# A change to a kernel

A Trainium2 kernel in raw Bass. Each change is traced through the code before it is run; then its result is given, and at the end why.

## The inputs

The reference program's inputs, by name, type and shape:

~~~text
x: int32 [64, 128]
L0_tok_lora_down: float32 [8000, 16]
L0_tok_lora_up: float32 [16, 1024]
L0_attn_A_log: float32 [1024, 16]
L0_attn_D: float32 [1024]
L0_attn_x_proj_w: float32 [64, 1024]
L0_attn_dt_proj_w: float32 [1024, 32]
L0_attn_dt_proj_b: float32 [1024]
L0_ffn_weight: float32 [1024, 1024]
L0_ffn_bias: float32 [1024]
~~~

## The kernel

This version passes the check below. Parts that the changes do not touch are left out, as marked.

~~~python
import concourse.bass as bass
from concourse import mybir
from contextlib import ExitStack
FP32 = mybir.dt.float32
BF16 = mybir.dt.bfloat16
I32 = mybir.dt.int32
U32 = mybir.dt.uint32
ALU = mybir.AluOpType
ACT = mybir.ActivationFunctionType
AX = mybir.AxisListType
P = 128
BATCH, SEQ = 64, 128
VOCAB, RANK = 8000, 16
DIM = 1024
STATE = 16
DTR = 32
XP = DTR + 2 * STATE
KT = DIM // P
GB = 4
GROUPS = BATCH // GB
GT = GB * SEQ
HT = KT // 2
HD = HT * P
STACK = 6 * RANK
UNITS = STATE * 2
# ... lines 26 to 28 left out
MIN_NORMAL = 2.0 ** -6
ROUND = 1.5 * 2.0 ** 20
WEIGHT_PARTS = (0, 1, 2, 0, 1, 0)
W_X = 0
W_Z = W_X + DIM
W_H = W_Z + DIM
W_D = W_H + DIM
W_G = W_D + DIM
W_BC = W_G + RANK
# ... lines 38 to 59 stand in the diff
PLAN_FIRST = slot_plan(0, False, True)
PLAN = [slot_plan(0, True, True), slot_plan(1, True, True)]
PLAN_LAST = slot_plan(1, True, False)
N0 = len(PROLOGUE)
NG = len(PLAN[0]) + len(PLAN[1])
assert N0 % 2 == 0 and NG % 2 == 0 and UNITS % NP == 0 and UNITS % NH == 0 and UNITS % NDA == 0
def static(g, value):
    return isinstance(g, int) and g == value
def slot_at(g, h, kind, arg):
    if static(g, 0) and h == 0:
# ... lines 70 to 73 left out
def slot_no(g, h, kind, arg):
    return g * NG + (N0 - 2 + slot_at(g, h, kind, arg))
def slot_side(g, h, kind, arg):
    return slot_at(g, h, kind, arg) % 2
TAIL = slot_no(GROUPS - 1, 1, "S", UNITS - 1) + 1
def setup_stage(nc, d, s):
    with ExitStack() as ctx:
        sb = lambda name, shape, dt: ctx.enter_context(nc.sbuf_tensor(name, shape, dt))
        pb = lambda name, shape, dt: ctx.enter_context(nc.psum_tensor(name, shape, dt))
        sem = lambda name: ctx.enter_context(nc.semaphore(name))
# ... lines 84 to 94 left out
        part = sb("part", [RANK, 3, W_COLS], BF16)
# ... lines 96 to 100 left out
        ids_in, u_in, a_in, w_in, d_in = (sem(n) for n in ("ids_in", "u_in", "a_in", "w_in", "d_in"))
        ident_ok, zero_ok, uc_ok, uct_done, uct_ok = (sem(n) for n in ("ident_ok", "zero_ok", "uc_ok", "uct_done", "uct_ok"))
        m_done, m_ok, z_done, part_ok, stacked = (sem(n) for n in ("m_done", "m_ok", "z_done", "part_ok", "stacked"))
        a_exp, dve_chain = sem("a_exp"), sem("dve_chain")
        block = ctx.enter_context(nc.Block())
        @block.sync
        def _(sp):
            sp.dma_start(w16[:, W_H:W_H + DIM], d["lora_up"]).then_inc(u_in, 16)
            sp.dma_start(xpw[:, :, :], d["xp_wT"].rearrange("(k p) n -> p k n", p=P)).then_inc(w_in, 16)
            sp.dma_start(dtw[:, :], d["dt_wT"]).then_inc(w_in, 16)
            sp.dma_start(drow[:, :], d["D"].to_broadcast([RANK, DIM])).then_inc(d_in, 16)
            sp.dma_start(s["dtb"][:, :], d["dt_b"]).then_inc(d_in, 16)
            for i in range(3):
                sp.wait_ge(part_ok, i + 1)
                for c, which in enumerate(WEIGHT_PARTS):
                    if which == i:
                        sp.dma_start(s["wst"][c * RANK:(c + 1) * RANK, :], part[:, i, :]).then_inc(stacked, 16)
            sp.wait_ge(stacked, 16 * len(WEIGHT_PARTS))
            sp.wait_ge(d_in, 32)
# ... lines 120 to 132 left out
        def _(pe):
            pe.wait_ge(ident_ok, 1)
            pe.wait_ge(uc_ok, 1)
            for k in range(KT):
                last = nc.tensor.transpose(p_ut[:, k * RANK:(k + 1) * RANK], w16[:, W_X + k * P:W_X + (k + 1) * P],
                                           s["ident"][0:RANK, 0:RANK])
            last.then_inc(uct_done, 1)
# ... lines 140 to 145 left out
            for k in range(KT):
                last = nc.tensor.matmul(p_m[0:DTR, 0:RANK], xpw[:, k, 0:DTR], uct[:, k, :], start=k == 0, stop=k == KT - 1)
            last.then_inc(m_done, 1)
            pe.wait_ge(m_ok, 1)
            for j in range(2):
                last = nc.tensor.matmul(p_z[0:RANK, j * 512:(j + 1) * 512], mdt[:, :], dtw[:, j * 512:(j + 1) * 512],
                                        start=True, stop=True)
            last.then_inc(z_done, 1)
        @block.vector
        def _(dve):
            chain = [0]
            def link(ins):
                chain[0] += 1
                ins.then_inc(dve_chain, 1)
                dve.wait_ge(dve_chain, chain[0])
# ... lines 161 to 163 left out
            nc.vector.tensor_scalar(w16[:, W_X:W_X + DIM], w16[:, W_H:W_H + DIM], usum[:, 1:2], None, ALU.add).then_inc(uc_ok, 1)
            dve.wait_ge(uct_done, 1)
            nc.vector.tensor_copy(uct[:, :, :], p_ut[:, 0:KT * RANK].rearrange("p (k n) -> p k n", k=KT)).then_inc(uct_ok, 1)
# ... lines 167 to 181 left out
            nc.vector.tensor_copy(part[:, 0, :], w16[:, :]).then_inc(part_ok, 1)
            dve.wait_ge(part_ok, 1)
            link(nc.vector.tensor_tensor(rest[:, :], w16[:, :], part[:, 0, :], ALU.subtract))
            nc.vector.tensor_copy(part[:, 1, :], rest[:, :]).then_inc(part_ok, 1)
            dve.wait_ge(part_ok, 2)
            nc.vector.tensor_tensor(part[:, 2, :], rest[:, :], part[:, 1, :], ALU.subtract).then_inc(part_ok, 1)
def scan_stage(nc, d, s):
    with ExitStack() as ctx:
        sb = lambda name, shape, dt: ctx.enter_context(nc.sbuf_tensor(name, shape, dt))
        pb = lambda name, shape, dt: ctx.enter_context(nc.psum_tensor(name, shape, dt))
        sem = lambda name: ctx.enter_context(nc.semaphore(name))
# ... lines 193 to 203 left out
        idcur = sb("idcur", [P, GB], U32)
# ... lines 205 to 207 left out
        wexp = sb("wexp", [P, DIM], FP32)
        wrow = sb("wrow", [1, P], FP32)
        ones = sb("ones1", [1, P], FP32)
        bnext = sb("bnext", [P, GB, STATE], FP32)
        bcur = sb("bcur", [P, GB, STATE], FP32)
# ... lines 213 to 219 stand in the diff
        v = sb("v", [P, 2, GB, HD], FP32)
        da = sb("da", [P, NDA, 2, GT], FP32)
        hs = sb("hs", [P, NH, 2 * GT], FP32)
        ps = sb("ps", [P, NP, 2, GT], FP32)
        h2t = sb("h2t", [P, HT, GT], FP32)
        h2o = sb("h2o", [P, 2, 2, HD], FP32)
        slot = pb("slot", [P, 2, 2 * GT], FP32)
        yp = pb("yp", [P, HT, GT], FP32)
        names = ("da_ready v_ready slot_full slot_read p_ready r_done y_read est_ready gathered z_ready e_ready "
                 "sp_ready dt_ready var_ready bcur_ready h2_stored c_stored h2o_ready zero_ok").split()
        (da_ready, v_ready, slot_full, slot_read, p_ready, r_done, y_read, est_ready, gathered, z_ready, e_ready,
         sp_ready, dt_ready, var_ready, bcur_ready, h2_stored0, c_stored, h2o_ready, zero_ok) = (sem(n) for n in names)
        pool_chain, dve_chain, eg_ok, mhalf_ok, w_in, wmax_col, wmax_row, wmax_one, wmax_bc, ones_ok, wq_ok = (
# ... lines 233 to 239 stand in the diff
        ident, wst = s["ident"], s["wst"]
        CHAIN = 14
        wraw = [ring[:, :, :, :].rearrange("p a b c -> p (a b c)").rearrange("p (k n) -> p k n", n=DIM)
                for ring in (v, ps)]
        def prep_slot(g, h, kind, arg):
            if isinstance(g, int) and g < 0:
                return PROLOGUE.index((kind, arg)), PROLOGUE.index((kind, arg)) % 2
            return slot_no(g, h, kind, arg), slot_side(g, h, kind, arg)
        def jobs(h, u, last):
            got = PREP_AT[h].get(u, [])
            return [] if last and h == 1 else got
        def z_no(g, h, q):
            return q if isinstance(g, int) and g < 0 else g * 4 + (2 + 2 * h + q)
# ... lines 253 to 268 left out
        def _(sp):
            def c_job(g, ahead):
                no, _ = prep_slot(g, 1, "C", 0)
                sp.wait_ge(slot_read, no + 1)
                sp.dma_start(d["c"][bass.ds(ahead, 1), :, :].rearrange("o n t -> (o n) t"),
                             ct[:, :]).then_inc(c_stored, 16)
                sp.wait_ge(c_stored, ahead * 16 + 16)
                for c in range(4):
                    if not (isinstance(g, int) and g < 0):
                        sp.wait_ge(p_ready, unit_no(g, 1, 8 * c + 7) + 1)
                    sp.dma_start(cbc[:, 4 * c:4 * c + 4, :],
                                 d["c"][bass.ds(ahead, 1), 4 * c:4 * c + 4, :].rearrange("o n t -> o (n t)")
                                 .to_broadcast([P, 4 * GT])).then_inc(c_loaded[c], 16)
# ... lines 282 to 288 stand in the diff
                if not (isinstance(g, int) and g == 0):
                    h2_job(g, 0, g - 1, 1)
                h2_job(g, 1, g, 0)
                if not last:
                    c_job(g, g + 1)
            wv = d["ffn_wT"].rearrange("(a k p) n -> a p k n", p=P, a=2)
            for i in range(2):
                sp.dma_start(wraw[i], wv[i]).then_inc(w_in, 16)
            c_job(-1, 0)
            groups(nc.sync, body)
            h2_job(GROUPS, 0, GROUPS - 1, 1)
            for bp in range(2):
                sp.wait_ge(h2_stored[bp], 16 * 2 * GROUPS)
        @block.gpsimd
        def _(pool):
            def ids_job(ahead):
                nc.gpsimd.tensor_copy(idcur[:, :], s["idx"][:, bass.ds(ahead * GB, GB)]).then_inc(pool_chain, 1)
            def gather_job():
                for b in range(GB):
                    nc.gpsimd.indirect_dma_start(
                        out=eraw[:, b, :], out_offset=None, in_=d["lora_down"],
                        in_offset=bass.IndirectOffsetOnAxis(ap=idcur[:, b:b + 1], axis=0)).then_inc(gathered, 16)
            def split(src, i, ahead, c):
# ... lines 312 to 315 left out
                nc.gpsimd.tensor_tensor(view[:, :, 0:3, :], times(src, 3), unit(3), ALU.mult).then_inc(pool_chain, 1)
                pool.wait_ge(pool_chain, at + 1)
                nc.gpsimd.tensor_tensor(erest[:, :, :], src, view[:, :, 0, :], ALU.subtract).then_inc(pool_chain, 1)
                pool.wait_ge(pool_chain, at + 2)
                nc.gpsimd.tensor_tensor(view[:, :, 3:5, :], times(erest[:, :, :], 2), unit(2), ALU.mult).then_inc(pool_chain, 1)
                pool.wait_ge(pool_chain, at + 3)
                nc.gpsimd.tensor_tensor(view[:, :, 5, :], erest[:, :, :], view[:, :, 3, :], ALU.subtract).then_inc(est_ready, 1)
                pool.wait_ge(est_ready, ahead * 2 + (i + 1))
            def split_job(ahead):
                pool.wait_ge(gathered, ahead * (16 * GB) + 16 * GB)
                split(eraw[:, :, :], 0, ahead, 1)
            def rstd_job(ahead):
# ... lines 328 to 331 left out
                nc.gpsimd.tensor_tensor(var[:, 2, :], var[:, 1, :], var[:, 1, :], ALU.mult).then_inc(pool_chain, 1)
                pool.wait_ge(pool_chain, at + 2)
                nc.gpsimd.tensor_tensor(var[:, 3, :], var[:, 2, :], var[:, 0, :], ALU.mult).then_inc(pool_chain, 1)
                pool.wait_ge(pool_chain, at + 3)
                nc.gpsimd.tensor_tensor(var[:, 2, :], var[:, 3, :], mhalf[:, :], ALU.mult).then_inc(pool_chain, 1)
                pool.wait_ge(pool_chain, at + 4)
                nc.gpsimd.tensor_tensor(var[:, 3, :], var[:, 2, :], c15[:, :], ALU.add).then_inc(pool_chain, 1)
                pool.wait_ge(pool_chain, at + 5)
                nc.gpsimd.tensor_tensor(var[:, 4, :], var[:, 3, :], var[:, 1, :], ALU.mult).then_inc(pool_chain, 1)
                pool.wait_ge(pool_chain, at + 6)
                nc.gpsimd.tensor_tensor(esc[:, :, :], eraw[:, :, :], var[:, 4, :].unsqueeze(2).to_broadcast([P, GB, RANK]),
# ... lines 343 to 352 stand in the diff
                if n % 4 == 0 and q == 0 and h == 0:
                    pool.wait_ge(c_loaded[n // 4], g * 16 + 16)
                pool.wait_ge(slot_read, sno + 1)
                b = back(g, h, u, NP)
                if b:
                    pool.wait_ge(r_done, unit_no(*b) + 1)
                nc.gpsimd.tensor_tensor(ps[:, u % NP, :, :], hs[:, u % NH, :].rearrange("p (j t) -> p j t", j=2),
                                        cbc[:, n:n + 1, :].to_broadcast([P, 2, GT]), ALU.mult).then_inc(p_ready, 1)
            def body(g, last):
                for h in range(2):
                    for u in range(UNITS):
                        if h == 1 and u == GATHER_AT and not last:
                            pool.wait_ge(pool_chain, g * CHAIN + (CHAIN + 1))
                        cmul(g, h, u)
                        if last and h == 1:
                            continue
                        if h == 1 and u == GATHER_AT - 1:
                            ids_job(g + 1)
                        if h == 1 and u == GATHER_AT:
                            gather_job()
                        if h == 1 and u == SPLIT_AT:
# ... lines 374 to 382 stand in the diff
            ids_job(0)
            pool.wait_ge(pool_chain, 1)
            gather_job()
# ... lines 386 to 393 stand in the diff
        def _(act):
            def softplus_job(g, h, q):
# ... lines 396 to 402 stand in the diff
                b = back(g, h, 2 * n, 4)
                if b:
                    act.wait_ge(slot_full, slot_no(b[0], b[1], "S", b[2] + 1) + 1)
                for i in range(GB):
                    m = nc.scalar.activation(v[:, n % 2, i, :], ut[:, h, i, :], ACT.Copy, scale=bcur[:, i, n:n + 1])
                m.then_inc(v_ready, 1)
            def exp_a(g, h, u):
                n, q = u // 2, u % 2
                b = back(g, h, u, NDA)
                if b:
                    act.wait_ge(slot_read, slot_no(b[0], b[1], "S", b[2]) + 1)
# ... lines 414 to 420 left out
            def body(g, last):
                for h in range(2):
                    if h == 0:
                        no = slot_no(g - 1, 1, "C", 0) if not isinstance(g, int) or g > 0 else PROLOGUE.index(("C", 0))
                        act.wait_ge(slot_read, no + 1)
                        if not static(g, 0):
                            act.wait_ge(v_ready, g * (2 * STATE))
                        nc.scalar.activation(bcur[:, :, :], bnext[:, :, :], ACT.Copy).then_inc(bcur_ready, 1)
                        act.wait_ge(bcur_ready, g + 1)
                    if h == 1:
                        no = slot_no(g, 0, "U", 1)
                    else:
                        no = slot_no(g - 1, 1, "U", 1) if not isinstance(g, int) or g > 0 else PROLOGUE.index(("U", 1))
                    act.wait_ge(slot_read, no + 1)
                    for u in range(UNITS):
                        if u % 2 == 0:
                            b_mul(g, h, u // 2)
                        exp_a(g, h, u)
                        if last and h == 1:
                            continue
                        for q in range(2):
# ... lines 442 to 448 stand in the diff
            act.wait_ge(wq_ok, KT)
            groups(nc.scalar, body)
        @block.tensor
        def _(pe):
            def free_slot(no):
                if isinstance(no, int) and no < 2:
                    return
                pe.wait_ge(slot_read, no - 1)
            def trans(g, h, u):
                n, q = u // 2, u % 2
                no, side = slot_no(g, h, "S", u), slot_side(g, h, "S", u)
                free_slot(no)
                if q == 0:
                    pe.wait_ge(v_ready, g * (2 * STATE) + (h * STATE + n + 1))
# ... lines 463 to 481 left out
            def h2_trans(no, side, bp, yno):
                free_slot(no)
                pe.wait_ge(y_read, yno)
                for b in range(2):
                    for t in range(HT):
                        m = nc.tensor.transpose(slot[:, side, b * HD + t * P:b * HD + (t + 1) * P],
                                                h2t[:, t, (2 * bp + b) * P:(2 * bp + b + 1) * P], ident[:, :])
                m.then_inc(slot_full, 1)
            def prep(g, h, kind, arg, ahead):
                no, side = prep_slot(g, h, kind, arg)
# ... lines 492 to 498 left out
                if kind == "G":
                    pe.wait_ge(slot_read, prep_slot(g, h, "E", 0)[0] + 1)
# ... lines 501 to 503 left out
                if kind == "C":
                    pe.wait_ge(slot_read, prep_slot(g, h, "R", 0)[0] + 1)
# ... lines 506 to 514 left out
                if kind == "U":
                    pe.wait_ge(slot_read, prep_slot(g, h, "X", arg)[0] + 1)
# ... lines 517 to 521 left out
            def body(g, last):
                for h in range(2):
                    first = isinstance(g, int) and g == 0 and h == 0
                    for u in range(UNITS):
                        trans(g, h, u)
                        if u in (LAG, LAG + 1):
                            residual(g, h, u - LAG)
# ... lines 529 to 537 stand in the diff
            pe.wait_ge(wmax_col, 1)
            nc.tensor.transpose(yp[0:1, 0, 0:P], wabs[:, 2:3], ident[:, :]).then_inc(wmax_row, 1)
            pe.wait_ge(wmax_one, 1)
            nc.tensor.matmul(yp[:, 1, 0:1], ones[0:1, :], wrow[0:1, 0:1], start=True, stop=True).then_inc(wmax_bc, 1)
            for kind, arg in PROLOGUE:
                prep(-1, 1, kind, arg, 0)
            groups(nc.tensor, body)
            for u in range(UNITS - LAG, UNITS):
                reduce_n(GROUPS - 1, 1, u)
            for bp in range(2):
                no, side = TAIL + bp, bp
                h2_trans(no, side, bp, 4 * GROUPS)
        @block.vector
        def _(dve):
            def scan(g, h, u):
                no, side = slot_no(g, h, "S", u), slot_side(g, h, "S", u)
                dve.wait_ge(da_ready, unit_no(g, h, u) + 1)
                dve.wait_ge(slot_full, no + 1)
# ... lines 556 to 558 left out
                nc.vector.tensor_tensor_scan(hs[:, u % NH, :], da[:, u % NDA, :, :].rearrange("p j t -> p (j t)"),
                                             slot[:, side, :], 0.0, ALU.mult, ALU.add).then_inc(slot_read, 1)
            def y_out(g, h, q):
                dve.wait_ge(r_done, unit_no(g, h, UNITS - 2 + q) + 1)
                nc.vector.tensor_copy(h2t[:, 2 * q:2 * q + 2, :], yp[:, 2 * q:2 * q + 2, :]).then_inc(y_read, 1)
            def h2_out(no, side, bp, g, h):
                dve.wait_ge(slot_full, no + 1)
                blk = g * 2 + h
                if not (isinstance(blk, int) and blk == 0):
# ... lines 568 to 579 stand in the diff
                if kind in "ER":
                    m = nc.vector.tensor_copy(et[:, int(kind == "R"), :], slot[:, side, :].bitcast(BF16)[0:STACK, 0:GT])
                if kind == "G":
                    nc.vector.tensor_tensor(eg[:, :, :], slot[:, side, 0:GB * RANK].rearrange("p (b n) -> p b n", b=GB),
                                            eraw[:, :, :], ALU.mult).then_inc(slot_read, 1)
                    dve.wait_ge(slot_read, no + 1)
                    nc.vector.reduce_sum(vsum[:, :], eg[:, :, :], axis=AX.X).then_inc(eg_ok, 1)
                    dve.wait_ge(eg_ok, ahead + 1)
                    nc.vector.tensor_scalar(var[:, 0, :], vsum[:, :], 0.0, EPS, ALU.max, ALU.add).then_inc(var_ready, 1)
# ... lines 589 to 595 left out
                if kind == "Z":
                    z = z_no(g, h, arg)
                    if not (isinstance(z, int) and z == 0):
                        dve.wait_ge(dt_ready, z)
                    for j in range(2):
                        k = (1 - h) * HT + 2 * arg + j
                        m = nc.vector.tensor_scalar(zb[:, j, :], slot[:, side, j * GT:(j + 1) * GT],
                                                    s["dtb"][:, k:k + 1], None, ALU.add)
                    m.then_inc(slot_read, 1)
                    dve.wait_ge(slot_read, no + 1)
# ... lines 606 to 612 stand in the diff
                    m = nc.vector.tensor_copy(ut[:, 1 - h, :, arg * 2 * P:(arg + 1) * 2 * P],
                                              slot[:, side, :].rearrange("p (b c) -> p b c", b=GB))
                m.then_inc(slot_read, 1)
            def body(g, last):
                for h in range(2):
                    first = isinstance(g, int) and g == 0 and h == 0
                    gp, hp = (g - 1, 1) if h == 0 else (g, 0)
                    for u in range(UNITS):
# ... lines 621 to 634 stand in the diff
            chain = [0]
            def link(ins):
                chain[0] += 1
                ins.then_inc(dve_chain, 1)
                dve.wait_ge(dve_chain, chain[0])
            dve.wait_ge(w_in, 32)
            for i in range(2):
                link(nc.vector.tensor_reduce(wabs[:, i:i + 1], wraw[i], AX.XY, ALU.max, apply_absolute_value=True))
            nc.vector.tensor_tensor(wabs[:, 2:3], wabs[:, 0:1], wabs[:, 1:2], ALU.max).then_inc(wmax_col, 1)
            dve.wait_ge(wmax_row, 1)
            nc.vector.reduce_max(wrow[0:1, 0:1], yp[0:1, 0, 0:P], axis=AX.X).then_inc(wmax_one, 1)
# ... lines 646 to 648 left out
            def round_weight(k):
# ... lines 650 to 653 left out
                link(nc.vector.tensor_tensor(wk, wk, wexp[:, :], ALU.add))
                nc.vector.tensor_tensor(s["wq"][:, k, :], wk, wexp[:, :], ALU.subtract).then_inc(wq_ok, 1)
                dve.wait_ge(wq_ok, k + 1)
            for i, (kind, arg) in enumerate(PROLOGUE):
                prep(-1, 1, kind, arg, 0)
                if i < KT:
                    round_weight(i)
            groups(nc.vector, body)
            for q in range(2):
# ... lines 663 to 668 stand in the diff
        pb = lambda name, shape, dt: ctx.enter_context(nc.psum_tensor(name, shape, dt))
        sem = lambda name: ctx.enter_context(nc.semaphore(name))
        UN = 4
        TURNS = BATCH // UN
        ms = sb("ms", [P, 4, BATCH], FP32)
        dev = sb("dev", [P, BATCH, 4], FP32)
        mean = sb("mean", [P, BATCH], FP32)
        std = sb("std", [P, BATCH], FP32)
        rstd = sb("rstd", [P, BATCH], FP32)
        ext = sb("ext", [P, 2, BATCH], FP32)
        sc = sb("sc", [P, BATCH], FP32)
        nb = sb("nb", [P, BATCH], FP32)
        cm = sb("cm", [P, 4], FP32)
        row = sb("row2", [1, P], FP32)
# ... lines 683 to 698 stand in the diff
        names = ("identb_ok bias_in var_ok std_ok cm_ok row_done max_ok bc_done ones_ok scale_ok dve_chain h2_used "
                 "v_ready hb_ready q_ready qp_ready qt_ready acc_ready o_ready").split()
# ... lines 701 to 707 stand in the diff
        def turns(engine, body):
            body(0)
            with engine.Fori(1, TURNS) as i:
# ... lines 711 to 765 stand in the diff
            nc.tensor.transpose(p_m[0:1, 0:P], cm[:, 0:1], s["ident"][:, :]).then_inc(row_done, 1)
            pe.wait_ge(ones_ok, 1)
            pe.wait_ge(max_ok, 1)
            nc.tensor.matmul(p_m[:, P:P + 1], ones[0:1, :], row[0:1, 0:1], start=True, stop=True).then_inc(bc_done, 1)
            pe.wait_ge(identb_ok, 1)
            def transposes(i, j):
                pe.wait_ge(q_ready, i * UN + (j + 1))
                if not (static(i, 0) and j < 2):
                    pe.wait_ge(qt_ready, i * UN + (j - 1))
                for k in range(KT):
                    t = nc.tensor.transpose(qp[:, j % 2, k * P:(k + 1) * P], q[:, j % 2, k * P:(k + 1) * P], identb[:, :])
                t.then_inc(qp_ready, 1)
            def products(i, j):
                pe.wait_ge(qt_ready, i * UN + (j + 1))
                if not (static(i, 0) and j < 2):
# ... lines 781 to 788 stand in the diff
                    transposes(i, j)
                    if not (static(i, 0) and j == 0):
                        products(i, j - 1)
            turns(nc.tensor, body)
            products(TURNS - 1, UN - 1)
        @block.vector
        def _(dve):
            chain = [0]
            def link(ins):
                chain[0] += 1
                ins.then_inc(dve_chain, 1)
                dve.wait_ge(dve_chain, chain[0])
            part = s["stats"][:, :, :, :].rearrange("p b h (a c) -> p b (h a) c", c=3)
            link(nc.vector.reduce_sum(ms[:, 0, :], part[:, :, :, 1], axis=AX.X))
            link(nc.vector.tensor_scalar(mean[:, :], ms[:, 0, :], 0.25, None, ALU.mult))
# ... lines 804 to 808 left out
            nc.vector.tensor_scalar(ms[:, 1, :], ms[:, 0, :], 1.0 / DIM, EPS, ALU.mult, ALU.add).then_inc(var_ok, 1)
            dve.wait_ge(std_ok, 1)
            link(nc.vector.reciprocal(rstd[:, :], std[:, :]))
            link(nc.vector.tensor_tensor(ext[:, 0, :], s["hmax"][:, :, 0], s["hmax"][:, :, 1], ALU.max))
            link(nc.vector.tensor_tensor(ext[:, 1, :], s["hmin"][:, :, 0], s["hmin"][:, :, 1], ALU.min))
# ... lines 814 to 816 left out
            link(nc.vector.tensor_tensor(ext[:, 0, :], ext[:, 0, :], rstd[:, :], ALU.mult))
            nc.vector.reduce_max(cm[:, 0:1], ext[:, 0, :], axis=AX.X).then_inc(cm_ok, 1)
# ... lines 819 to 821 left out
            nc.vector.reduce_max(row[0:1, 0:1], p_m[0:1, 0:P], axis=AX.X).then_inc(max_ok, 1)
            dve.wait_ge(bc_done, 1)
            link(nc.vector.tensor_scalar(cm[:, 1:2], p_m[:, P:P + 1], 1e-12, 1.0 / FP8_MAX, ALU.max, ALU.mult))
            link(nc.vector.reciprocal(cm[:, 2:3], cm[:, 1:2]))
# ... lines 826 to 863 stand in the diff
    d["h2"] = nc.dram_tensor("h2_scratch", (BATCH * SEQ, DIM), FP32, kind="Internal").ap()
    d["c"] = nc.dram_tensor("c_scratch", (GROUPS, STATE, GT), FP32, kind="Internal").ap()
    with ExitStack() as ctx:
        s = {}
        for name, shape, dt in (
                ("ident", [P, P], FP32),
                ("winv", [P, 1], FP32),
                ("stats", [P, BATCH, 2, 6], FP32),
                ("hmax", [P, BATCH, 2], FP32),
# ... lines 873 to 909 left out
~~~

## The check

Each version is built for the chip and then run in the instruction-level simulator with its race detector on. The run must end, and the outputs must be finite and agree with the reference within bounds. A version can fail by a data race, a semaphore race, a deadlock, NaN or inf, wrong values, a read of memory that it has not written, or a refusal by the build. The simulator fills memory that was never written with NaN and refuses most reads of bytes that still belong to an earlier tile.

## Change 1, to the kernel above

~~~diff
--- before.py
+++ after.py
@@ -38,22 +38,22 @@
 W_COLS = W_BC + 2 * STATE
 LAG = 3
 NDA, NH, NP = 2, 2, 4
-F_AT = 6
+F_AT = {6: 0, 9: 1}
 PREP_AT = {
-    0: {8: [("Z", 0)], 13: [("X", 0)], 14: [("U", 0), ("Z", 1)], 19: [("X", 1)], 20: [("U", 1)]},
-    1: {8: [("E", 0)], 9: [("G", 0)], 13: [("R", 0)], 14: [("C", 0)], 15: [("Z", 0)], 20: [("X", 0)],
-        21: [("U", 0), ("Z", 1)], 26: [("X", 1)], 27: [("U", 1)]},
+    0: {11: [("Z", 0)], 16: [("X", 0)], 17: [("U", 0)], 18: [("Z", 1)], 23: [("X", 1)], 24: [("U", 1)]},
+    1: {7: [("E", 0)], 8: [("G", 0)], 12: [("R", 0)], 13: [("C", 0)], 14: [("Z", 0)], 18: [("X", 0)],
+        19: [("U", 0)], 20: [("Z", 1)], 24: [("X", 1)], 25: [("U", 1)]},
 }
 PROLOGUE = [("E", 0), ("G", 0), ("R", 0), ("C", 0), ("Z", 0), ("X", 0), ("U", 0), ("Z", 1), ("X", 1), ("U", 1)]
-GATHER_AT, SPLIT_AT, RSTD_AT = 2, 6, 10
+GATHER_AT, SPLIT_AT, RSTD_AT = 2, 5, 9
 Z_AT = {h: {q: u for u, jobs in PREP_AT[h].items() for kind, q in jobs if kind == "Z"} for h in (0, 1)}
-ACT_AFTER, DT_AFTER = 3, 4
+ACT_AFTER = 3
 def slot_plan(h, final, prep):
     plan = []
     for u in range(UNITS):
         plan.append(("S", u))
-        if final and u == F_AT:
-            plan += [("F", 0), ("F", 1)]
+        if final and u in F_AT:
+            plan.append(("F", F_AT[u]))
         if prep:
             plan += PREP_AT[h].get(u, [])
     return plan
@@ -213,7 +213,6 @@
         cbc = sb("cbc", [P, STATE, GT], FP32)
         zb = sb("zb", [P, 2, GT], FP32)
         ez = sb("ez", [P, 2, GT], FP32)
-        m30 = sb("m30", [P, 1], FP32)
         ux = sb("ux", [P, 2, GT], FP32)
         dtt = sb("dtt", [P, 2, HT, GT], FP32)
         ut = sb("u_tok", [P, 2, GB, HD], FP32)
@@ -233,7 +232,6 @@
             sem(n) for n in ("pool_chain", "dve_chain1", "eg_ok", "mhalf_ok", "w_in1", "wmax_col", "wmax_row",
                              "wmax_one", "wmax_bc", "ones_ok1", "wq_ok"))
         h2_stored = [h2_stored0, sem("h2_stored1")]
-        m30_ok = sem("m30_ok")
         c_loaded = [sem(f"c_loaded{c}") for c in range(4)]
         block = ctx.enter_context(nc.Block())
         h2v = d["h2"].rearrange("(b p) c -> p b c", p=P)
@@ -282,7 +280,7 @@
             def h2_job(g, h, gp, hp):
                 for bp in range(2):
                     fno = (gp * 2 + hp) * 2 + bp
-                    sp.wait_ge(h2o_ready, fno * 2 + 2)
+                    sp.wait_ge(h2o_ready, fno + 1)
                     sp.dma_start(h2v[:, bass.ds(gp * GB + 2 * bp, 2), hp * HD:(hp + 1) * HD],
                                  h2o[:, bp, :, :]).then_inc(h2_stored[bp], 16)
             def body(g, last):
@@ -343,10 +341,6 @@
                                         ALU.mult).then_inc(pool_chain, 1)
                 pool.wait_ge(pool_chain, at + 7)
                 split(esc[:, :, :], 1, ahead, 11)
-            def dt_job(g, h, q, hn):
-                z = z_no(g, h, q)
-                pool.wait_ge(sp_ready, z + 1)
-                nc.gpsimd.tensor_tensor(dtt[:, hn, 2 * q:2 * q + 2, :], zb[:, :, :], ez[:, :, :], ALU.add).then_inc(dt_ready, 1)
             def cmul(g, h, u):
                 n, q = u // 2, u % 2
                 sno = slot_no(g, h, "S", u)
@@ -374,9 +368,6 @@
                             split_job(g + 1)
                         if h == 1 and u == RSTD_AT:
                             rstd_job(g + 1)
-                        for q in range(2):
-                            if u == Z_AT[h][q] + DT_AFTER:
-                                dt_job(g, h, q, 1 - h)
             nc.gpsimd.memset(mhalf[:, :], -0.5)
             nc.gpsimd.memset(one[:, :], 1.0)
             nc.gpsimd.memset(c15[:, :], 1.5).then_inc(mhalf_ok, 1)
@@ -386,8 +377,6 @@
             pool.wait_ge(mhalf_ok, 1)
             split_job(0)
             rstd_job(0)
-            for q in range(2):
-                dt_job(-1, 1, q, 0)
             pool.wait_ge(wq_ok, KT)
             groups(nc.gpsimd, body)
         @block.scalar
@@ -396,7 +385,6 @@
                 z = z_no(g, h, q)
                 act.wait_ge(z_ready, z + 1)
                 nc.scalar.activation(ez[:, :, :], ez[:, :, :], ACT.Exp).then_inc(e_ready, 1)
-                nc.scalar.activation(zb[:, :, :], zb[:, :, :], ACT.Relu, bias=m30[:, :])
                 act.wait_ge(e_ready, z + 1)
                 nc.scalar.activation(ez[:, :, :], ez[:, :, :], ACT.Ln, bias=1.0).then_inc(sp_ready, 1)
             def b_mul(g, h, n):
@@ -442,7 +430,6 @@
                             if u == Z_AT[h][q] + ACT_AFTER:
                                 softplus_job(g, h, q)
             nc.scalar.preload_act_table_set("natural_log_exp_and_others")
-            act.wait_ge(m30_ok, 1)
             for q in range(2):
                 softplus_job(-1, 1, q)
             act.wait_ge(zero_ok, 1)
@@ -529,9 +516,9 @@
                         b = back(g, h, u, LAG)
                         if b:
                             reduce_n(*b)
-                        if u == F_AT and not first:
-                            for bp in range(2):
-                                h2_trans(slot_no(g, h, "F", bp), slot_side(g, h, "F", bp), bp, g * 4 + 2 * h)
+                        if u in F_AT and not first:
+                            bp = F_AT[u]
+                            h2_trans(slot_no(g, h, "F", bp), slot_side(g, h, "F", bp), bp, g * 4 + 2 * h)
                         for kind, arg in jobs(h, u, last):
                             prep(g, h, kind, arg, g + 1)
             pe.wait_ge(ones_ok, 1)
@@ -568,12 +555,15 @@
                     dve.wait_ge(h2_stored[bp], blk * 16)
                 tile = g * GB + 2 * bp
                 for b in range(2):
-                    part = slot[:, side, b * HD:(b + 1) * HD]
-                    nc.vector.bn_stats(s["stats"][:, bass.ds(tile + b, 1), h, :].rearrange("p o f -> p (o f)"), part)
-                    nc.vector.tensor_scalar(h2o[:, bp, b, :], part, 1.0, None, ALU.mult, ALU.max,
-                                            accum_out=s["hmax"][:, bass.ds(tile + b, 1), h]).then_inc(h2o_ready, 1)
-                nc.vector.tensor_reduce(s["hmin"][:, bass.ds(tile, 2), h],
-                                        slot[:, side, :].rearrange("p (b c) -> p b c", b=2), AX.X, ALU.min).then_inc(slot_read, 1)
+                    m = nc.vector.tensor_scalar(h2o[:, bp, b, :], slot[:, side, b * HD:(b + 1) * HD], 1.0, None, ALU.mult,
+                                                ALU.max, accum_out=s["hmax"][:, bass.ds(tile + b, 1), h])
+                m.then_inc(slot_read, 1)
+            def h2_stats(no, bp, g, h):
+                tile = g * GB + 2 * bp
+                dve.wait_ge(slot_read, no + 1)
+                for b in range(2):
+                    nc.vector.bn_stats(s["stats"][:, bass.ds(tile + b, 1), h, :].rearrange("p o f -> p (o f)"), h2o[:, bp, b, :])
+                nc.vector.tensor_reduce(s["hmin"][:, bass.ds(tile, 2), h], h2o[:, bp, :, :], AX.X, ALU.min).then_inc(h2o_ready, 1)
             def prep(g, h, kind, arg, ahead):
                 no, side = prep_slot(g, h, kind, arg)
                 dve.wait_ge(slot_full, no + 1)
@@ -606,7 +596,11 @@
                     nc.vector.tensor_scalar(ez[:, :, :], zb[:, :, :], 30.0, None, ALU.min).then_inc(z_ready, 1)
                     return
                 if kind == "X":
-                    dve.wait_ge(dt_ready, z_no(g, h, arg) + 1)
+                    z = z_no(g, h, arg)
+                    dve.wait_ge(sp_ready, z + 1)
+                    nc.vector.tensor_tensor(dtt[:, 1 - h, 2 * arg:2 * arg + 2, :], zb[:, :, :], ez[:, :, :],
+                                            ALU.max).then_inc(dt_ready, 1)
+                    dve.wait_ge(dt_ready, z + 1)
                     m = nc.vector.tensor_tensor(ux[:, :, :], slot[:, side, :].rearrange("p (j t) -> p j t", j=2),
                                                 dtt[:, 1 - h, 2 * arg:2 * arg + 2, :], ALU.mult)
                 if kind == "U":
@@ -621,14 +615,16 @@
                         scan(g, h, u)
                         if not first and u in (LAG - 2, LAG - 1):
                             y_out(gp, hp, u - (LAG - 2))
-                        if u == F_AT and not first:
-                            for bp in range(2):
-                                h2_out(slot_no(g, h, "F", bp), slot_side(g, h, "F", bp), bp, gp, hp)
+                        if u in F_AT and not first:
+                            bp = F_AT[u]
+                            h2_out(slot_no(g, h, "F", bp), slot_side(g, h, "F", bp), bp, gp, hp)
+                        if u - 1 in F_AT and not first:
+                            bp = F_AT[u - 1]
+                            h2_stats(slot_no(g, h, "F", bp), bp, gp, hp)
                         for kind, arg in jobs(h, u, last):
                             prep(g, h, kind, arg, g + 1)
             nc.vector.tensor_copy(identb[:, :], ident[:, :])
             nc.vector.memset(ones[:, :], 1.0).then_inc(ones_ok, 1)
-            nc.vector.memset(m30[:, :], -30.0).then_inc(m30_ok, 1)
             for c in range(NDA):
                 z0 = nc.vector.memset(da[:, c, :, :].rearrange("p j (b t) -> p (j b) t", t=SEQ)[:, :, 0:1], 0.0)
             z0.then_inc(zero_ok, 1)
@@ -663,6 +659,7 @@
                 y_out(GROUPS - 1, 1, q)
             for bp in range(2):
                 h2_out(TAIL + bp, bp, bp, GROUPS - 1, 1)
+                h2_stats(TAIL + bp, bp, GROUPS - 1, 1)
 def ffn_stage(nc, d, s):
     with ExitStack() as ctx:
         sb = lambda name, shape, dt: ctx.enter_context(nc.sbuf_tensor(name, shape, dt))
@@ -683,16 +680,18 @@
         ones = sb("ones2", [1, P], FP32)
         identb = sb("identb", [P, P], BF16)
         wq = s["wq"]
-        bias = sb("bias", [P, DIM], FP32)
+        brow = sb("brow", [1, 2, DIM], FP32)
+        bpart = sb("bpart", [1, 3, DIM], BF16)
+        bst = sb("bst", [3, DIM], BF16)
+        ones3 = sb("ones3", [3, P], BF16)
         h2 = sb("h2_in", [P, UN, DIM], FP32)
-        hb = sb("hb", [P, 2, DIM], FP32)
         v = sb("v2", [P, 2, DIM], FP32)
         e = sb("e2", [P, DIM], FP32)
-        m = sb("m2", [P, DIM], FP32)
-        w = sb("w2", [P, DIM], FP32)
+        m = sb("m2", [P, 2, DIM], FP32)
+        w = sb("w2", [P, 2, DIM], FP32)
         q = sb("q2", [P, 2, DIM], BF16)
         qt = sb("qt", [P, 2, KT, P], BF16)
-        o = sb("o", [P, 2, DIM], FP32)
+        o = sb("o", [P, 4, DIM], FP32)
         p_m = pb("p_m", [P, 512], FP32)
         qp = pb("qp", [P, 2, KT * P], BF16)
         acc = pb("acc", [P, 2, DIM], FP32)
@@ -701,7 +700,9 @@
         (identb_ok, bias_in, var_ok, std_ok, cm_ok, row_done, max_ok, bc_done, ones_ok, scale_ok, dve_chain, _,
          v_ready, hb_ready, q_ready, qp_ready, qt_ready, acc_ready, o_ready) = (sem("f_" + n) for n in names)
         h2_in = [sem(f"f_h2_in{j}") for j in range(UN)]
-        o_out = [sem(f"f_o_out{j}") for j in range(2)]
+        o_out = [sem(f"f_o_out{j}") for j in range(UN)]
+        e_done = sem("f_e_done")
+        m_ready, w_ready, bpart_ok, bst_in, ones3_ok = (sem("f_" + n) for n in ("m_ready", "w_ready", "bpart_ok", "bst_in", "ones3_ok"))
         block = ctx.enter_context(nc.Block())
         h2v = d["h2"].rearrange("(b p) c -> p b c", p=P)
         ov = d["out"].rearrange("(b p) c -> p b c", p=P)
@@ -711,55 +712,64 @@
                 body(i)
         @block.sync
         def _(sp):
-            sp.dma_start(bias[:, :], d["ffn_b"].to_broadcast([P, DIM])).then_inc(bias_in, 16)
+            sp.dma_start(brow[:, 0, :], d["ffn_b"]).then_inc(bias_in, 16)
+            sp.wait_ge(bpart_ok, 1)
+            for i in range(3):
+                sp.dma_start(bst[i:i + 1, :], bpart[:, i, :]).then_inc(bst_in, 16)
             def body(i):
                 for j in range(UN):
-                    if not static(i, 0):
-                        sp.wait_ge(v_ready, i * UN + (j - UN + 1))
-                        sp.wait_ge(hb_ready, i * UN + (j - UN + 1))
-                    sp.dma_start(h2[:, j, :], h2v[:, bass.ds(i * UN + j, 1), :].rearrange("p o c -> p (o c)")).then_inc(h2_in[j], 16)
+                    sp.wait_ge(o_ready, i * UN + (j + 1))
+                    sp.dma_start(ov[:, bass.ds(i * UN + j, 1), :].rearrange("p o c -> p (o c)"), o[:, j, :]).then_inc(o_out[j], 16)
             turns(nc.sync, body)
+            for j in range(UN):
+                sp.wait_ge(o_out[j], 16 * TURNS)
         @block.gpsimd
         def _(pool):
-            pool.wait_ge(bias_in, 16)
             def body(i):
                 for j in range(UN):
-                    pool.wait_ge(h2_in[j], i * 16 + 16)
+                    pool.wait_ge(m_ready, i * UN + (j + 1))
                     if not (static(i, 0) and j < 2):
-                        pool.wait_ge(o_ready, i * UN + (j - 1))
-                    nc.gpsimd.tensor_tensor(hb[:, j % 2, :], h2[:, j, :], bias[:, :], ALU.add).then_inc(hb_ready, 1)
+                        pool.wait_ge(q_ready, i * UN + (j - 1))
+                    nc.gpsimd.tensor_tensor(w[:, j % 2, :], v[:, j % 2, :], m[:, j % 2, :], ALU.add).then_inc(w_ready, 1)
             turns(nc.gpsimd, body)
         @block.scalar
         def _(act):
+            def load(i, j):
+                act.dma_start(h2[:, j, :], h2v[:, bass.ds(i * UN + j, 1), :].rearrange("p o c -> p (o c)")).then_inc(h2_in[j], 16)
+            for j in range(UN):
+                load(0, j)
             act.wait_ge(var_ok, 1)
             nc.scalar.activation(std[:, :], ms[:, 1, :], ACT.Sqrt).then_inc(std_ok, 1)
             act.wait_ge(scale_ok, 1)
-            def store(i, j):
-                act.wait_ge(o_ready, i * UN + (j + 1))
-                act.dma_start(ov[:, bass.ds(i * UN + j, 1), :].rearrange("p o c -> p (o c)"), o[:, j % 2, :]).then_inc(o_out[j % 2], 16)
-            def body(i):
-                for j in range(UN):
-                    act.wait_ge(h2_in[j], i * 16 + 16)
-                    if not (static(i, 0) and j < 2):
-                        act.wait_ge(q_ready, i * UN + (j - 1))
-                    nc.scalar.activation(v[:, j % 2, :], h2[:, j, :], ACT.Identity, bias=nb[:, bass.ds(i * UN + j, 1)],
-                                         scale=sc[:, bass.ds(i * UN + j, 1)]).then_inc(v_ready, 1)
-                    if not (static(i, 0) and j == 0):
-                        qt_copy(i, j - 1)
-                    if not (static(i, 0) and j < 2):
-                        store(i, j - 2)
             def qt_copy(i, j):
                 act.wait_ge(qp_ready, i * UN + (j + 1))
                 if not (static(i, 0) and j < 2):
                     act.wait_ge(acc_ready, i * UN + (j - 1))
                 nc.scalar.activation(qt[:, j % 2, :, :], qp[:, j % 2, :].rearrange("p (k t) -> p k t", k=KT),
                                      ACT.Copy).then_inc(qt_ready, 1)
-            turns(nc.scalar, body)
+            def body(i, last=False):
+                for j in range(UN):
+                    act.wait_ge(h2_in[j], i * 16 + 16)
+                    if not (static(i, 0) and j < 2):
+                        act.wait_ge(w_ready, i * UN + (j - 1))
+                    nc.scalar.activation(v[:, j % 2, :], h2[:, j, :], ACT.Identity, bias=nb[:, bass.ds(i * UN + j, 1)],
+                                         scale=sc[:, bass.ds(i * UN + j, 1)]).then_inc(v_ready, 1)
+                    if not (static(i, 0) and j < 2):
+                        qt_copy(i, j - 2)
+                    if j == 0 and not static(i, 0):
+                        act.wait_ge(o_ready, i * UN)
+                        load(i, UN - 1)
+                    if j > 0 and not last:
+                        act.wait_ge(o_ready, i * UN + j)
+                        load(i + 1, j - 1)
+            def first_and_last(body):
+                body(0)
+                with nc.scalar.Fori(1, TURNS - 1) as i:
+                    body(i)
+                body(TURNS - 1, True)
+            first_and_last(body)
+            qt_copy(TURNS - 1, UN - 2)
             qt_copy(TURNS - 1, UN - 1)
-            store(TURNS - 1, UN - 2)
-            store(TURNS - 1, UN - 1)
-            for j in range(2):
-                act.wait_ge(o_out[j], 16 * BATCH // 2)
         @block.tensor
         def _(pe):
             pe.wait_ge(cm_ok, 1)
@@ -781,8 +791,13 @@
                     pe.wait_ge(o_ready, i * UN + (j - 1))
                 for n in range(2):
                     for k in range(KT):
-                        t = nc.tensor.matmul(acc[:, j % 2, n * HD:(n + 1) * HD], qt[:, j % 2, k, :],
-                                             wq[:, k, n * HD:(n + 1) * HD], start=k == 0, stop=k == KT - 1)
+                        nc.tensor.matmul(acc[:, j % 2, n * HD:(n + 1) * HD], qt[:, j % 2, k, :],
+                                         wq[:, k, n * HD:(n + 1) * HD], start=k == 0, stop=False)
+                    if static(i, 0) and j == 0 and n == 0:
+                        pe.wait_ge(bst_in, 48)
+                        pe.wait_ge(ones3_ok, 1)
+                    t = nc.tensor.matmul(acc[:, j % 2, n * HD:(n + 1) * HD], ones3[:, :], bst[:, n * HD:(n + 1) * HD],
+                                         start=False, stop=True)
                 t.then_inc(acc_ready, 1)
             def body(i):
                 for j in range(UN):
@@ -826,38 +841,47 @@
             link(nc.vector.tensor_tensor(cm[:, 3:4], cm[:, 1:2], s["winv"][:, :], ALU.mult))
             link(nc.vector.tensor_scalar(sc[:, :], rstd[:, :], cm[:, 2:3], None, ALU.mult))
             nc.vector.scalar_tensor_tensor(nb[:, :], mean[:, :], -1.0, sc[:, :], ALU.mult, ALU.mult).then_inc(scale_ok, 1)
-            def round_tile(i, j):
-                c = i * (3 * UN) + (chain0 + 3 * j)
+            nc.vector.memset(ones3[:, :], 1.0).then_inc(ones3_ok, 1)
+            link(nc.vector.reciprocal(cm[:, 2:3], cm[:, 3:4]))
+            dve.wait_ge(bias_in, 16)
+            link(nc.vector.tensor_scalar(brow[:, 0, :], brow[:, 0, :], cm[0:1, 2:3], None, ALU.mult))
+            link(nc.vector.tensor_copy(bpart[:, 0, :], brow[:, 0, :]))
+            link(nc.vector.tensor_tensor(brow[:, 1, :], brow[:, 0, :], bpart[:, 0, :], ALU.subtract))
+            link(nc.vector.tensor_copy(bpart[:, 1, :], brow[:, 1, :]))
+            nc.vector.tensor_tensor(bpart[:, 2, :], brow[:, 1, :], bpart[:, 1, :], ALU.subtract).then_inc(bpart_ok, 1)
+            def exponent(i, j):
                 dve.wait_ge(v_ready, i * UN + (j + 1))
+                if not (static(i, 0) and j == 0):
+                    dve.wait_ge(m_ready, i * UN + j)
                 nc.vector.tensor_scalar(e[:, :].bitcast(I32), v[:, j % 2, :].bitcast(I32), EXP_BITS, None,
-                                        ALU.bitwise_and).then_inc(dve_chain, 1)
-                dve.wait_ge(dve_chain, c + 1)
-                nc.vector.tensor_scalar(m[:, :], e[:, :], MIN_NORMAL, ROUND, ALU.max, ALU.mult).then_inc(dve_chain, 1)
-                dve.wait_ge(dve_chain, c + 2)
-                nc.vector.tensor_tensor(w[:, :], v[:, j % 2, :], m[:, :], ALU.add).then_inc(dve_chain, 1)
-                dve.wait_ge(dve_chain, c + 3)
+                                        ALU.bitwise_and).then_inc(e_done, 1)
+            def constant(i, j):
+                dve.wait_ge(e_done, i * UN + (j + 1))
+                nc.vector.tensor_scalar(m[:, j % 2, :], e[:, :], MIN_NORMAL, ROUND, ALU.max, ALU.mult).then_inc(m_ready, 1)
+            def rounded(i, j):
+                dve.wait_ge(w_ready, i * UN + (j + 1))
                 if not (static(i, 0) and j < 2):
                     dve.wait_ge(qp_ready, i * UN + (j - 1))
-                nc.vector.tensor_tensor(q[:, j % 2, :], w[:, :], m[:, :], ALU.subtract).then_inc(q_ready, 1)
-            def output(i, j):
+                nc.vector.tensor_tensor(q[:, j % 2, :], w[:, j % 2, :], m[:, j % 2, :], ALU.subtract).then_inc(q_ready, 1)
+            def output(i, j, first=False):
                 dve.wait_ge(acc_ready, i * UN + (j + 1))
-                dve.wait_ge(hb_ready, i * UN + (j + 1))
-                if static(i, 0) and j < 2:
-                    pass
-                elif j < 2:
-                    dve.wait_ge(o_out[j % 2], i * 32 + 16 * (j // 2))
-                else:
-                    dve.wait_ge(o_out[j % 2], i * 32 + 16)
-                nc.vector.scalar_tensor_tensor(o[:, j % 2, :], acc[:, j % 2, :], cm[:, 3:4], hb[:, j % 2, :],
+                if not static(i, 0):
+                    dve.wait_ge(o_out[j], i * 16)
+                nc.vector.scalar_tensor_tensor(o[:, j, :], acc[:, j % 2, :], cm[:, 3:4], h2[:, j, :],
                                                ALU.mult, ALU.add).then_inc(o_ready, 1)
             def body(i):
                 for j in range(UN):
-                    round_tile(i, j)
-                    if not (static(i, 0) and j < 2):
-                        gi, gj = (i, j - 2) if j >= 2 else (i - 1, j + 2)
+                    exponent(i, j)
+                    if not (static(i, 0) and j < 1):
+                        gi, gj = (i, j - 1) if j >= 1 else (i - 1, j + 3)
+                        rounded(gi, gj)
+                    constant(i, j)
+                    if not (static(i, 0) and j < 3):
+                        gi, gj = (i, j - 3) if j >= 3 else (i - 1, j + 1)
                         output(gi, gj)
-            chain0 = chain[0]
             turns(nc.vector, body)
+            rounded(TURNS - 1, UN - 1)
+            output(TURNS - 1, UN - 3)
             output(TURNS - 1, UN - 2)
             output(TURNS - 1, UN - 1)
 def build(nc, d):
~~~

### Trace

1. Diff in order.
- F_AT becomes {6: 0, 9: 1}. PREP_AT, SPLIT_AT and RSTD_AT move, and DT_AFTER goes.
- m30 and m30_ok go. h2_job waits `fno + 1`.
- Pool loses dt_job and ACT loses the Relu.
- PE and DVE issue one F per F_AT entry.
- h2_out writes h2o and hmax from slot. The new h2_stats reads h2o, writes stats and hmin, and increments h2o_ready.
- X now computes dtt on DVE from zb and ez with max, and increments dt_ready.
- FFN buffers: bias and hb go. brow, bpart, bst and ones3 arrive. m and w get two slots and o gets four.
- FFN engines: SP loads the bias and stores o. Pool adds w. ACT loads h2, makes v and copies qt. PE adds a K=3 bias matmul. DVE is split into exponent, constant, rounded and output.

2. Slot numbering. Half 0 has 32 S + 2 F + 6 = 40 slots and half 1 has 32 + 2 + 10 = 44, so NG = 84, which is even, and N0 = 10. PLAN_FIRST has 38 slots, so group 0 half 1 begins at 48 = 10 - 2 + 40. PE and DVE both visit S, then F, then prep for each u, which matches slot_plan. The numbers stay aligned.

3. Is softplus still right? zb = z and ez = ln(1 + exp(min(z, 30))). Below 30, softplus exceeds z, so max picks ez. Above 30, max picks z. Ordering: `dve.wait_ge(sp_ready, z + 1)` covers ACT's Ln, DVE wrote zb itself and waited on slot_read, and `dve.wait_ge(dt_ready, z + 1)` stands before ux reads dtt. The numbers are 0, 1 in the prologue, 2, 3 at g=0 h=0, and 4, 5 at h=1. The next Z waits dt_ready ≥ z. Values and order hold.

4. Can X block the scan stage? In half 1, Z0 is at 14, the ACT job at 17 and X0 at 18. ACT at 17 needs z_ready from DVE at 14 and a scan of unit 15, neither of which depends on X0. Half 0 has 14 before 16 and 21 before 23, and Z1 of half 1 has 23 before 24. Pool's rstd at 9 needs var_ready from G at 8, and R comes at 12. No cycle in the printed lines.

5. h2_out and h2_stats. The second tensor_scalar increments slot_read to no+1. h2_stats waits for exactly that before reading h2o, and its reduce increments h2o_ready once per bp. SP waits (gp*2+hp)*2+bp+1, giving 1, 2, 3, 4 and so on. Reuse of h2o waits `h2_stored[bp]` ≥ blk*16. h2t is rewritten by y_out only after DVE has waited for F1's slot_full. Closed by those waits.

6. Bias path. DVE waits bias_in 16, scales by 1/cm3, and splits into three bf16 rows with a link after each dependent write. bpart_ok releases three DMAs, and PE waits bst_in 48 and ones3_ok 1 in products(0, 0), before its first bias matmul. ones3 [3,128] against bst [3,512] fills one bank per n. The result acc*cm3 + h2 includes the bias once. The cm[:, 2:3] rewrite follows the linked read in sc. Growth is about 20 KiB with the other FFN buffers small, so no space sum is needed.

7. v, m, w slots. For tile t, ACT waits w_ready ≥ t-1, so Pool's add of tile t-2 is complete. Pool started after m_ready, which follows e_done for that tile, so v is free. Pool waits q_ready ≥ t-1 before refilling w[t%2]. m[t%2] is rewritten by constant(t) after its wait for e_done ≥ t+1, which exponent(t) raises, issued after rounded(t-2), while Pool's read of it was waited for through w_ready. These reuses close.

8. The new h2 reload on ACT. Body(0) lines in order, for each j:
`act.wait_ge(h2_in[j], ...)`, the w_ready wait if j ≥ 2, the activation incrementing v_ready, qt_copy(j-2) if j ≥ 2, then `if j > 0 and not last: act.wait_ge(o_ready, i * UN + j)` and `load(i + 1, j - 1)`.
- j=0: v_ready becomes 1, no qt_copy, no reload.
- j=1: v_ready becomes 2, no qt_copy, then the wait is o_ready ≥ 0*4+1 = 1.

Who supplies o_ready = 1 while ACT stands there with v_ready at 2?

9. o_ready is incremented only by `output` on DVE. DVE body(0):
- j=0: exponent(0) at v_ready ≥ 1, constant(0) gives m_ready 1.
- j=1: exponent(1) at v_ready ≥ 2, then rounded(0, 0) after Pool's w_ready 1 gives q_ready 1, then constant(1). No output, because `not (static(i, 0) and j < 3)` is false.
- j=2: `dve.wait_ge(v_ready, i * UN + (j + 1))` = 3. v_ready is 2.

The first output, (0, 0), comes at j=3, past this wait. v_ready 3 is produced by ACT's j=2 activation, behind its own wait for o_ready ≥ 1.

10. Could another path free it? output(0, 0) also needs acc_ready 1. PE products(0, 0) waits qt_ready 1, from qt_copy(0, 0), which ACT issues only at j=2, also behind the same wait. So a second cycle closes: ACT waits for o_ready, the output for acc_ready, PE for qt_ready, and qt_ready comes from ACT. The wait is in ACT's own queue, and the Trainium skill's overview gives each engine its own instruction stream, so later ACT instructions do not pass it. SP only waits for o_ready, and Pool for m_ready 3. Nothing else increments o_ready or v_ready.

11. A middle turn would show the same. At i=5, j=0, ACT waits o_ready ≥ 20, but output of tile 19 sits at DVE tile 22, which needs v_ready 23 while ACT has produced 21. The lag of output (three tiles) is longer than the reload's lag of one.

12. Weighing. The scan changes close by their waits, and the bias and rotating slots close by count. The FFN reload wait at i=0, j=1 is unmet on every schedule, and no printed race or bad value comes before it. The forecast is a permanent stall in the first FFN turn, with ACT on o_ready ≥ 1, DVE on v_ready ≥ 3 and PE on qt_ready ≥ 1.

Verdict before the run: it deadlocks (chance of passing: 2 in 100).

### Result

The version deadlocked.

~~~text
DeadlockException: Deadlock detected!
simulate(): machine quiescent with 37 timeline(s) still parked — deadlock:
  core 0 I-7588: parked on SemWait { wait: SyncWait { sync_type: semaphore, id: 170, ant_name: Some("f_o_ready"), wait_mode: sem_ge_imm, wait_value: Some(1), wait_reg: None }, receive_overhead_ns: 0 }
  core 0 I-7647: parked on SemWait { wait: SyncWait { sync_type: semaphore, id: 180, ant_name: Some("f_m_ready"), wait_mode: sem_ge_imm, wait_value: Some(3), wait_reg: None }, receive_overhead_ns: 8 }
  core 0 I-7697: parked on SemWait { wait: SyncWait { sync_type: semaphore, id: 170, ant_name: Some("f_o_ready"), wait_mode: sem_ge_imm, wait_value: Some(1), wait_reg: None }, receive_overhead_ns: 4 }
  core 0 I-7867: parked on SemWait { wait: SyncWait { sync_type: semaphore, id: 166, ant_name: Some("f_q_ready"), wait_mode: sem_ge_imm, wait_value: Some(2), wait_reg: None }, receive_overhead_ns: 29 }
~~~

## Trying a fix

Steps 8 to 10 found it: f_o_ready ≥ 1 is parked twice, fitting ACT's reload and SP's store; f_m_ready ≥ 3 is Pool, f_q_ready ≥ 2 PE's transposes(0, 1). The list is cut. Reloads must follow output's three-tile lag: at tile t, wait t-2, load t+1.

~~~diff
--- before.py
+++ after.py
@@ -757,10 +757,10 @@
                     if not (static(i, 0) and j < 2):
                         qt_copy(i, j - 2)
-                    if j == 0 and not static(i, 0):
-                        act.wait_ge(o_ready, i * UN)
-                        load(i, UN - 1)
-                    if j > 0 and not last:
-                        act.wait_ge(o_ready, i * UN + j)
-                        load(i + 1, j - 1)
+                    if j < UN - 1 and not static(i, 0):
+                        act.wait_ge(o_ready, i * UN + (j - 2))
+                        load(i, j + 1)
+                    if j == UN - 1 and not last:
+                        act.wait_ge(o_ready, i * UN + (j - 2))
+                        load(i + 1, 0)
             def first_and_last(body):
                 body(0)
~~~

At tile t, ACT has issued v(t) and qt_copy(t-2), enough for DVE to reach output(t-3) and raise o_ready to t-2. That output is the last reader of the slot that tile t+1 takes. Tiles 4 to 63 load once each, in slot order. The remaining risk is a race or wrong value in the rotating slots or bias matmul, which the stall hid; their printed waits close by count. Chance of passing: 86 in 100.

The patched version passed the check.

The run confirms that the stall is gone and that nothing behind it fails the check; the patched version was not run on a chip. It cures the fault. "Reloads must follow output's three-tile lag" holds for reloads in ACT's queue at that point; SP could issue `load` for tile t+4 after its store's wait for output(t). Reloads stay on ACT, but lose lead: tile t+1, instead of t+3, is asked for at tile t.

## Why change 1 failed

The deciding rule comes from the code: an increment must not stand behind a wait that needs it. Before the change, SP's own queue reloaded h2 after v_ready and hb_ready, so the wait for a free h2 slot was not in ACT's queue; ACT waited there only for the loaded data, on h2_in. The Trainium skill's overview gives each engine its own instruction stream, synchronised by semaphores, so a chip would hang too (not run).

The trace in hindsight. The verdict of the trace, a deadlock in the first FFN turn, was right. Steps 8 and 9 decided it.

Step 12 is false in "PE on qt_ready ≥ 1". PE's body calls `transposes(i, j)` before `products(i, j - 1)`, so at j=1 it parks on q_ready ≥ 2, as printed. rounded(0, 1) would supply that count, behind DVE's wait for v_ready 3. Step 10's second cycle is a true dependency, but PE had not reached that wait.

Step 11's numbers hold for tile 20. The patched version passed, so the scan changes, the bias path and the rotating slots held in the check, as steps 2 to 7 argued.

To carry over. When a buffer reload moves into a compute engine's queue, compare the tile whose release it waits for with how many tiles that same engine must already have issued before the consumer releases it, starting from the first trip.
